# Memory-value product formed by one small product per chunk and head-by-head transposes, and expert gates broadcast through three stacked bf16 parts

A Trainium2 kernel in raw Bass, reviewed for correctness before it was run.

## The reference

~~~python
import numpy as np
import jax
import jax.numpy as jnp
def _softmax(x, axis=-1):
    return jax.nn.softmax(x, axis=axis)
def _gelu(x):
    return jax.nn.gelu(x, approximate=True)
def _silu(x):
    return jax.nn.silu(x)
def _sigmoid(x):
    return jax.nn.sigmoid(x)
def _layernorm(x, axis=-1, eps=1e-05):
    m = jnp.mean(x, axis=axis, keepdims=True)
    v = jnp.var(x, axis=axis, keepdims=True)
    return (x - m) / jnp.sqrt(v + eps)
def _scatter_add(tgt, idx, src, axis=0):
    return tgt.at[idx].add(src)
def _segment_sum(src, seg, n):
    return jax.ops.segment_sum(src, seg, n)
kernel_name = 'mk_prb_d1_jaxref_r8_f4b245'
def setup_inputs(seed: int=0):
    np.random.seed(seed)
    _w = jnp.asarray
    def _L0_attn_setup():
        import jax, jax.numpy as jnp
        import numpy as np
        from jax import lax
        B, N, DIM = (2, 256, 128)
        HEADS, DHEAD = (16, 64)
        NUM_MEM_KV = 16
        SPARSE_TOPK = 64
        INNER = HEADS * DHEAD
        key = jax.random.key(seed)
        ks = jax.random.split(key, 10)
        s = 0.02
        return {'x': jax.random.normal(ks[0], (B, N, DIM), dtype=jnp.float32), 'Wq': jax.random.normal(ks[1], (DIM, INNER), dtype=jnp.float32) * s, 'Wk': jax.random.normal(ks[2], (DIM, INNER), dtype=jnp.float32) * s, 'Wv': jax.random.normal(ks[3], (DIM, INNER), dtype=jnp.float32) * s, 'pre_proj': jax.random.normal(ks[4], (HEADS, HEADS), dtype=jnp.float32), 'post_proj': jax.random.normal(ks[5], (HEADS, HEADS), dtype=jnp.float32), 'mem_k': jax.random.normal(ks[6], (HEADS, NUM_MEM_KV, DHEAD), dtype=jnp.float32), 'mem_v': jax.random.normal(ks[7], (HEADS, NUM_MEM_KV, DHEAD), dtype=jnp.float32), 'Wo': jax.random.normal(ks[8], (INNER, DIM), dtype=jnp.float32) * s, 'bo': jnp.zeros((DIM,), dtype=jnp.float32)}
    _L0_attn_in = _L0_attn_setup()
    def _L0_ffn_setup():
        import jax, jax.numpy as jnp
        import numpy as np
        HIDDEN = 128
        MOE_FF = 64
        SHARED_FF = 352
        NUM_EXPERTS = 16
        TOP_K = 2
        NORM_TOPK = True
        key = jax.random.key(seed)
        ks = jax.random.split(key, 8)
        s = 0.02
        return {'layer_input': jax.random.normal(ks[0], (1, 256, HIDDEN), dtype=jnp.float32), 'gate_w': jax.random.normal(ks[1], (NUM_EXPERTS, HIDDEN), dtype=jnp.float32) * s, 'w_gate_up': jax.random.normal(ks[2], (NUM_EXPERTS, HIDDEN, 2 * MOE_FF), dtype=jnp.float32) * s, 'w_down': jax.random.normal(ks[3], (NUM_EXPERTS, MOE_FF, HIDDEN), dtype=jnp.float32) * s, 'shared_w_gate': jax.random.normal(ks[4], (SHARED_FF, HIDDEN), dtype=jnp.float32) * s, 'shared_w_up': jax.random.normal(ks[5], (SHARED_FF, HIDDEN), dtype=jnp.float32) * s, 'shared_w_down': jax.random.normal(ks[6], (HIDDEN, SHARED_FF), dtype=jnp.float32) * s, 'shared_gate_w': jax.random.normal(ks[7], (1, HIDDEN), dtype=jnp.float32) * s}
    _L0_ffn_in = _L0_ffn_setup()
    _d = {'L0_attn_x': _L0_attn_in['x'], 'L0_attn_Wq': _L0_attn_in['Wq'], 'L0_attn_Wk': _L0_attn_in['Wk'], 'L0_attn_Wv': _L0_attn_in['Wv'], 'L0_attn_pre_proj': _L0_attn_in['pre_proj'], 'L0_attn_post_proj': _L0_attn_in['post_proj'], 'L0_attn_mem_k': _L0_attn_in['mem_k'], 'L0_attn_mem_v': _L0_attn_in['mem_v'], 'L0_attn_Wo': _L0_attn_in['Wo'], 'L0_attn_bo': _L0_attn_in['bo'], 'L0_ffn_gate_w': _L0_ffn_in['gate_w'], 'L0_ffn_w_gate_up': _L0_ffn_in['w_gate_up'], 'L0_ffn_w_down': _L0_ffn_in['w_down'], 'L0_ffn_shared_w_gate': _L0_ffn_in['shared_w_gate'], 'L0_ffn_shared_w_up': _L0_ffn_in['shared_w_up'], 'L0_ffn_shared_w_down': _L0_ffn_in['shared_w_down'], 'L0_ffn_shared_gate_w': _L0_ffn_in['shared_gate_w']}
    _x0 = _d['L0_attn_x']
    _d['L0_attn_x'] = jax.random.normal(jax.random.fold_in(jax.random.key(seed), 1), (1, 2048, 128), dtype=_x0.dtype)
    del _x0
    return _d
def reference(L0_attn_x, L0_attn_Wq, L0_attn_Wk, L0_attn_Wv, L0_attn_pre_proj, L0_attn_post_proj, L0_attn_mem_k, L0_attn_mem_v, L0_attn_Wo, L0_attn_bo, L0_ffn_gate_w, L0_ffn_w_gate_up, L0_ffn_w_down, L0_ffn_shared_w_gate, L0_ffn_shared_w_up, L0_ffn_shared_w_down, L0_ffn_shared_gate_w):
    def _L0_attn_ref(x, Wq, Wk, Wv, pre_proj, post_proj, mem_k, mem_v, Wo, bo):
        import jax, jax.numpy as jnp
        import numpy as np
        from jax import lax
        B, N, DIM = (2, 256, 128)
        HEADS, DHEAD = (16, 64)
        NUM_MEM_KV = 16
        SPARSE_TOPK = 64
        INNER = HEADS * DHEAD
        b, n, _ = x.shape
        h, m, d = mem_k.shape
        scale = d ** (-0.5)
        def split_heads(t):
            return t.reshape(b, n, h, d).transpose(0, 2, 1, 3)
        q = split_heads(x @ Wq)
        k = split_heads(x @ Wk)
        v = split_heads(x @ Wv)
        k = jnp.concatenate([jnp.broadcast_to(mem_k[None], (b, h, m, d)), k], axis=2)
        v = jnp.concatenate([jnp.broadcast_to(mem_v[None], (b, h, m, d)), v], axis=2)
        dots = jnp.einsum('bhid,bhjd->bhij', q, k) * scale
        neg = -jnp.finfo(dots.dtype).max
        dots = jnp.einsum('bhij,hk->bkij', dots, pre_proj)
        j = m + n
        ii = jnp.arange(n)[:, None]
        jj = jnp.arange(j)[None, :]
        causal = jj - m > ii
        dots = jnp.where(causal[None, None], neg, dots)
        top = lax.top_k(dots, SPARSE_TOPK)[0]
        vk = top[..., -1:]
        dots = jnp.where(dots < vk, neg, dots)
        attn = jax.nn.softmax(dots, axis=-1)
        attn = jnp.einsum('bhij,hk->bkij', attn, post_proj)
        out = jnp.einsum('bhij,bhjd->bhid', attn, v)
        out = out.transpose(0, 2, 1, 3).reshape(b, n, h * d)
        return out @ Wo + bo
    def _L0_ffn_ref(layer_input, gate_w, w_gate_up, w_down, shared_w_gate, shared_w_up, shared_w_down, shared_gate_w):
        import jax, jax.numpy as jnp
        import numpy as np
        HIDDEN = 128
        MOE_FF = 64
        SHARED_FF = 352
        NUM_EXPERTS = 16
        TOP_K = 2
        NORM_TOPK = True
        B, S, D = layer_input.shape
        x = layer_input.reshape(-1, D)
        N = x.shape[0]
        shared = jax.nn.silu(x @ shared_w_gate.T) * (x @ shared_w_up.T) @ shared_w_down.T
        shared = shared * jax.nn.sigmoid(x @ shared_gate_w.T)
        logits = x @ gate_w.T
        probs = jax.nn.softmax(logits.astype(jnp.float32), axis=-1)
        rw, sel = jax.lax.top_k(probs, TOP_K)
        if NORM_TOPK:
            rw = rw / rw.sum(axis=-1, keepdims=True)
        rw = rw.astype(x.dtype)
        combine = jnp.zeros((N, NUM_EXPERTS), x.dtype).at[jnp.arange(N)[:, None], sel].set(rw)
        gu = jnp.einsum('nd,edf->nef', x, w_gate_up)
        g, h = jnp.split(gu, 2, axis=-1)
        h = jax.nn.silu(g) * h
        expert_out = jnp.einsum('nef,efd,ne->nd', h, w_down, combine)
        out = expert_out + shared
        return out.reshape(B, S, D)
    x = L0_attn_x
    xn = _layernorm(x, axis=-1)
    x = x + _L0_attn_ref(xn, L0_attn_Wq, L0_attn_Wk, L0_attn_Wv, L0_attn_pre_proj, L0_attn_post_proj, L0_attn_mem_k, L0_attn_mem_v, L0_attn_Wo, L0_attn_bo) + _L0_ffn_ref(xn, L0_ffn_gate_w, L0_ffn_w_gate_up, L0_ffn_w_down, L0_ffn_shared_w_gate, L0_ffn_shared_w_up, L0_ffn_shared_w_down, L0_ffn_shared_gate_w)
    return x
_drawn_inputs = setup_inputs
def setup_inputs(seed=0):
    import zlib
    import numpy as np
    out = dict(_drawn_inputs(seed))
    spreads = {'L0_attn_bo': (0.0, 0.362)}
    factors = {'L0_ffn_gate_w': 8.0,
     'L0_ffn_w_gate_up': 8.0,
     'L0_ffn_w_down': 8.0,
     'L0_ffn_shared_w_gate': 8.0,
     'L0_ffn_shared_w_up': 8.0,
     'L0_ffn_shared_w_down': 8.0,
     'L0_ffn_shared_gate_w': 8.0}
    for name, (base, spread) in spreads.items():
        noise = np.random.default_rng([zlib.crc32(name.encode()), seed]).standard_normal(out[name].shape)
        drawn = base * np.exp(spread * noise) if base else spread * noise
        out[name] = jnp.asarray(drawn.astype(out[name].dtype))
    for name, factor in factors.items():
        out[name] = (out[name] * factor).astype(out[name].dtype)
    return out
~~~

## The kernel before

This version passed the check below.

Parts that the change does not touch are left out, as marked.

~~~python
import math
from contextlib import ExitStack
import concourse.bass as bass
from concourse import mybir
F32 = mybir.dt.float32
BF16 = mybir.dt.bfloat16
I32 = mybir.dt.int32
ALU = mybir.AluOpType
ACT = mybir.ActivationFunctionType
AXX = mybir.AxisListType.X
N = 2048
D = 128
P = 128
NB = N // P
HEADS = 16
DH = 64
MEM = 16
TOPK = 64
NCH = HEADS * DH // P
INNER = HEADS * DH
EXPERTS = 16
FF = 64
SHARED = 352
NPAIR = EXPERTS // 2
SBLK = [(0, 128), (128, 128), (256, 96)]
NJ = NPAIR + len(SBLK)
EPS = 1e-5
SCALE_BITS = 40
DOWN = 2.0 ** -SCALE_BITS
UP = 2.0 ** SCALE_BITS
MASKED = -2.0
LOWEST = -3.0e38
QUADS = NB * 4
WMAX = N + MEM
PIECE = 1024
NBLK = NB + 1
FIRST = 4
ACT_KEEPS = 4 * QUADS // 2
AIM = 60.2
NEAR = 4.1
ROUNDS = 4
NUDGE = 1.0 - 2.0 ** -24
NEXT = 1.0 + 0.75 * 2.0 ** -23
def width(q):
    return P * (q // 4 + 1) + MEM
def pieces(q):
    w = width(q)
    return [(a, min(a + PIECE, w)) for a in range(0, w, PIECE)]
def tpieces(q):
    nb = q // 4 + 2
    return [(a, min(a + 4, nb)) for a in range(0, nb, 4)]
def ring_items():
    items = [("query", 0)]
# ... lines 54 to 82 left out
RING = {item: i for i, item in enumerate(ring_items())}
SMALL = {item: i for i, item in enumerate(small_items())}
TURN = {(u, s): i for i, (u, s, _) in enumerate(search_order())}
STEP = {(u, s): i for i, (u, s) in enumerate((u, s) for u, s, _ in search_order() if s < ROUNDS - 1)}
# ... lines 87 to 90 left out
def build(nc, x, wq, wk, wv, pre, post, mem_k, mem_v, wo, bo, gate_w, w_gu, w_down, s_gate, s_up, s_down,
          s_gw, ident_d, sel_d, cmask_d, nz_d, kap_d, iota_d, out):
    ctx = ExitStack()
    with ctx:
        def sb(name, shape, dt=F32):
            return ctx.enter_context(nc.sbuf_tensor(name, shape, dt))
        def sem(name):
            return ctx.enter_context(nc.semaphore(name))
        S = sb("S", [P, 8, WMAX])
        E = sb("E", [P, 3, WMAX])
        Y = sb("Y", [P, WMAX])
        junk = sb("junk", [P, 2, WMAX], BF16)
        PT = sb("PT", [P, 2, NBLK * P])
        xnT = sb("xnT", [P, N])
        XN = sb("XN", [P, NB, D])
        M = sb("M", [P, HEADS * D])
        PV = sb("PV", [P, HEADS * D])
        MV = sb("MV", [MEM, HEADS * D])
        Kmem = sb("Kmem", [P, HEADS * MEM])
        acc = sb("acc", [P, NB, D])
        QT = sb("QT", [P, 2, 4 * P])
# ... lines 112 to 150 left out
        rinv = sb("rinv", [P, 2, 4])
        memPT = sb("memPT", [MEM, 2, 4, P])
        st = sb("st", [P, 8, NB])
        Sf = S[:, :, :].rearrange("p a b -> p (a b)")
        Ef = E[:, :, :].rearrange("p a b -> p (a b)")
        PTf = PT[:, :, :].rearrange("p a b -> p (a b)")
        wqkv = Sf[:, 0:3 * INNER].rearrange("p (t n) -> p t n", t=3)
        wT = Sf[:, 3072:3072 + 3 * INNER].rearrange("p (t c n) -> p t c n", t=3, c=NCH)
        woS = Sf[:, 6144:7168].rearrange("p (c n) -> p c n", c=NCH)
        memS = Sf[:, 7168:7424].rearrange("p (t n) -> p t n", t=2)
        memT = Sf[:, 7424:7680].rearrange("p (t c m) -> p t c m", t=2, c=NCH)
        preB = Sf[:, 7680:7808].rearrange("p (c k) -> p c k", c=NCH)
        postB = Sf[:, 7808:7936].rearrange("p (c k) -> p c k", c=NCH)
        preS = Sf[0:HEADS, 7936:7952]
        postS = Sf[0:HEADS, 7952:7968]
        postT = Sf[0:HEADS, 7968:7984]
        gateS = Sf[0:EXPERTS + 1, 7984:8112]
        gateT = Sf[:, 8112:8129]
        sel = Sf[0:EXPERTS + 1, 8192:8192 + 9 * P].rearrange("p (c n) -> p c n", c=9)
        wg = Sf[:, 9344:10368].rearrange("p (e f) -> p e f", e=EXPERTS)
        wu = Sf[:, 10368:11392].rearrange("p (e f) -> p e f", e=EXPERTS)
        wd = Sf[:, 11392:12416].rearrange("p (c n) -> p c n", c=NPAIR)
        shS = Sf[:, 12416:12416 + 6 * P].rearrange("p (t b n) -> p t b n", t=2, b=3)
        shT = Sf[:, 13184:13184 + 6 * P].rearrange("p (t b n) -> p t b n", t=2, b=3)
        sdS = Sf[:, 13952:13952 + SHARED]
        sdT = Sf[:, 14304:14304 + 3 * P].rearrange("p (b n) -> p b n", b=3)
        lg = Sf[:, 14688:14688 + NB * 17].rearrange("p (b e) -> p b e", b=NB)
        comb = Sf[:, 14960:14960 + NB * 17].rearrange("p (b e) -> p b e", b=NB)
        rt = Sf[:, 15232:15232 + 4 * NB * EXPERTS].rearrange("p (t b e) -> p t b e", t=4, b=NB)
        scaled = Ef[:, 0:4096].rearrange("p (t k n) -> p t k n", t=2, k=HEADS)
        scaledm = Ef[:, 4096:4608].rearrange("p (t k m) -> p t k m", t=2, k=HEADS)
        bob = Ef[:, 4608:4736]
        H = Ef[:, 0:5632].rearrange("p (j n) -> p j n", j=NJ)
        sg = PTf[:, 0:1024].rearrange("p (t n) -> p t n", t=2)
        su = PTf[:, 1024:2048].rearrange("p (t n) -> p t n", t=2)
        combT = Y[0:EXPERTS + 1, 0:N]
        xsq = PTf[:, 2048:4096].rearrange("p (b d) -> p b d", b=NB)
        R = [ctx.enter_context(nc.psum_tensor(f"R{i}", [P, PIECE], F32)) for i in range(2)]
        T = [ctx.enter_context(nc.psum_tensor(f"T{i}", [P, 512], F32)) for i in range(3)]
        F = T[2]
        Z = ctx.enter_context(nc.psum_tensor("Z", [P, 512], F32))
        x_loaded, consts_loaded, att_loaded, ffn_loaded = (sem(s) for s in (
            "x_loaded", "consts_loaded", "att_loaded", "ffn_loaded"))
        ones_set = sem("ones_set")
        casts_done = sem("casts_done")
        var_ready = sem("var_ready")
        std_ready = sem("std_ready")
        xn_ready = sem("xn_ready")
        tr_full, tr_taken = sem("tr_full"), sem("tr_taken")
        mixB_full, mixB_taken = sem("mixB_full"), sem("mixB_taken")
        scaled_ready, scaled_used = sem("scaled_ready"), sem("scaled_used")
        prod_taken = sem("prod_taken")
        gates_full, comb_ready = sem("gates_full"), sem("comb_ready")
        gates_taken = sem("gates_taken")
        gexp_ready, gexp_done = sem("gexp_ready"), sem("gexp_done")
        ct_full, ct_taken = sem("ct_full"), sem("ct_taken")
        gu_full, gate_read, h_ready = sem("gu_full"), sem("gate_read"), sem("h_ready")
        down_full, down_taken = sem("down_full"), sem("down_taken")
        dve_chain, pool_chain = sem("dve_chain"), sem("pool_chain")
        t_banks_zeroed = sem("t_banks_zeroed")
        ring_full, ring_taken = sem("ring_full"), sem("ring_taken")
        tp_full, tp_taken = sem("tp_full"), sem("tp_taken")
# ... lines 213 to 230 left out
        for t in range(3):
            for c0 in range(0, NCH, 4):
                blocks.append(([(wqkv[:, t, (c0 + i) * P:(c0 + i + 1) * P], P, P) for i in range(4)],
                               wT[:, t, c0:c0 + 4, :].rearrange("p c n -> p (c n)"), P, 512))
        blocks.append(([(memS[:, t, :], P, P) for t in range(2)],
                       memT[:, :, :, :].rearrange("p t c m -> p (t c m)"), P, 256))
        blocks.append(([(postS, HEADS, HEADS)], postT, HEADS, HEADS))
        n_att_tr = len(blocks)
        blocks.append(([(gateS, EXPERTS + 1, P)], gateT, P, EXPERTS + 1))
# ... lines 240 to 250 left out
        def _(sp):
            sp.dma_start(acc[:, :, :], x.rearrange("(b p) d -> p b d", p=P)).then_inc(x_loaded, 16)
            for t, w in enumerate((wq, wk, wv)):
                sp.dma_start(wqkv[:, t, :], w).then_inc(att_loaded, 16)
            sp.dma_start(woS, wo.rearrange("(c p) n -> p c n", p=P)).then_inc(att_loaded, 16)
            sp.dma_start(preS, pre).then_inc(att_loaded, 16)
            sp.dma_start(postS, post).then_inc(att_loaded, 16)
# ... lines 258 to 261 left out
            for b in range(NB):
                sp.wait_ge(rows_ready, b + 1)
                sp.dma_start(out[b * P:(b + 1) * P, :], acc[:, b, :]).then_inc(stored, 16)
            sp.wait_ge(stored, 16 * NB)
        @block.gpsimd
        def _(pool):
            chain = [0]
            def link(ins):
                chain[0] += 1
                ins.then_inc(pool_chain, 1)
                pool.wait_ge(pool_chain, chain[0])
            def beside(ins):
                chain[0] += 1
# ... lines 275 to 279 left out
            nc.gpsimd.memset(prior[:, 1, 1, :], 1.0).then_inc(ones_set, 1)
            pool.wait_ge(ones_set, 5)
            def start(q):
                pool.wait_ge(ring_taken, RING["query", q] + 1)
                if q > FIRST:
                    pool.wait_ge(small_full, SMALL["squares", q - 1] + 1)
                nc.gpsimd.tensor_tensor(sq[:], QT[:, q % 2, :], QT[:, q % 2, :], ALU.mult).then_inc(squares_ready, 1)
            G = nc.gpsimd
            def first_threshold(q):
                b, r = q % 2, q // 4
                pool.wait_ge(small_taken, SMALL["squares", q] + 1)
                link(G.tensor_tensor(sigma[:], sg2[:, b, :], powers[:, 0, :], ALU.pow))
                link(G.tensor_scalar(prior[:, b, 0, :], sigma[:], kap[:, r:r + 1], None, ALU.mult))
                G.tensor_scalar(tg[:, b, 0, 0, :], sigma[:], nz[:, r:r + 1], None, ALU.mult).then_inc(first_ready, 1)
                pool.wait_ge(first_ready, q - FIRST + 1)
            def step(u, s):
                q, c = u // 2, 2 * (u % 2)
                b, c = q % 2, slice(c, c + 2)
                pool.wait_ge(signs_summed, 2 * (TURN[u, s] + 1))
                first = 1 if s < 2 else 0
                d, same = diff[:, max(s - 1, 0), :, c], far[:, 0:1, c].to_broadcast([P, 2, 2])
                if s > 0:
                    beside(G.tensor_tensor(d, tg[:, b, s, :, c], tg[:, b, s - 1, :, c], ALU.subtract))
                link(G.tensor_scalar(miss[:, s, c], tg[:, b, s, 1, c], float(2 * AIM - width(q)), None, ALU.subtract))
                both = miss[:, s:s + 1, c].to_broadcast([P, 2 - first, 2])
                link(G.tensor_tensor(far[:, first:2, c], miss[:, s - 1 + first:s + 1, c], both, ALU.mult))
                link(G.tensor_scalar(far[:, first:2, c], far[:, first:2, c], (2 * NEAR) ** 2, None, ALU.is_gt))
# ... lines 307 to 311 left out
                if s > 0:
                    dg = diff[:, s - 1, 1:2, c].to_broadcast([P, 2, 2])
                    link(G.tensor_tensor(slope[:, :, c], d, dg, ALU.mult))
                    link(G.tensor_tensor(slope[:, :, c], slope[:, :, c], prior[:, b, :, c], ALU.add))
                    beside(G.tensor_tensor(move[:, c], move[:, c], slope[:, 0, c], ALU.mult))
                    link(G.tensor_tensor(inverse_[:, c], slope[:, 1, c], powers[:, 1, c], ALU.pow))
                    m = inverse_[:, c]
                else:
                    pool.wait_ge(pool_chain, chain[0])
                link(G.tensor_tensor(move[:, c], move[:, c], m, ALU.mult))
                if s < ROUNDS - 2:
                    ins = G.tensor_tensor(tg[:, b, s + 1, 0, c], tg[:, b, s, 0, c], move[:, c], ALU.subtract)
                else:
                    link(G.tensor_tensor(raw[:, 0, c], tg[:, b, s, 0, c], move[:, c], ALU.subtract))
                    link(G.tensor_scalar(raw[:, 1, c], raw[:, 0, c], 3.0, None, ALU.mult))
                    link(G.tensor_tensor(raw[:, 2, c], raw[:, 1, c], raw[:, 0, c], ALU.subtract))
                    ins = G.tensor_tensor(tg[:, b, s + 1, 0, c], raw[:, 1, c], raw[:, 2, c], ALU.subtract)
                ins.then_inc(step_ready, 1)
                pool.wait_ge(step_ready, STEP[u, s] + 1)
            def keep_memory(n):
                q, nk = n // 4, n // 16 + 1
                pool.wait_ge(tp_taken, tcount(n))
                pool.wait_ge(mem_kept, n)
                if q >= 2:
                    pool.wait_ge(ring_full, RING["out", q - 2] + 1)
                nc.gpsimd.tensor_copy(memPT[:, q % 2, n % 4, :], PT[0:MEM, n % 2, nk * P:(nk + 1) * P])\
                    .then_inc(mem_kept, 1)
            pool.wait_ge(consts_loaded, 16 * 7)
            for p in range(QUADS + 3):
                for h in range(4):
                    m = 4 * (p - 2) + h
                    if ACT_KEEPS <= m - 2 < 4 * QUADS:
                        keep_memory(m - 2)
                    for u, s in rounds_in(m):
                        if s < ROUNDS - 1:
                            step(u, s)
                    if h == 2 and needs_search(p):
                        first_threshold(p)
                if needs_search(p + 1):
                    start(p + 1)
        @block.scalar
        def _(act):
            for dst, src in ((ident[:], ident_d), (sel, sel_d.rearrange("k (c n) -> k c n", c=9)),
                             (cmask[:], cmask_d), (nz[:], nz_d), (kap[:], kap_d),
                             (iota[:, :, :], iota_d.rearrange("p (h k) -> p h k", h=4))):
                act.dma_start(dst, src).then_inc(consts_loaded, 16)
            act.dma_start(bob, bo.rearrange("(o n) -> o n", o=1).to_broadcast([P, D])).then_inc(consts_loaded, 16)
            act.dma_start(gateS[0:EXPERTS, :], gate_w).then_inc(ffn_loaded, 16)
            act.dma_start(gateS[EXPERTS:EXPERTS + 1, :], s_gw).then_inc(ffn_loaded, 16)
            act.dma_start(wg, w_gu[:, :, 0:FF].rearrange("e d f -> d e f")).then_inc(ffn_loaded, 16)
            act.dma_start(wu, w_gu[:, :, FF:2 * FF].rearrange("e d f -> d e f")).then_inc(ffn_loaded, 16)
            act.dma_start(wd, w_down.rearrange("(c t) f n -> (t f) c n", t=2)).then_inc(ffn_loaded, 16)
# ... lines 364 to 368 left out
            nc.scalar.activation(st[:, 3, :], st[:, 2, :], ACT.Sqrt).then_inc(std_ready, 1)
            for i, (_, dst, rows, cols) in enumerate(blocks):
                act.wait_ge(tr_full, i + 1)
                nc.scalar.activation(dst, T[i % 3][0:rows, 0:cols], ACT.Copy).then_inc(tr_taken, 1)
            for t, dst in enumerate((M, PV)):
                act.wait_ge(scaled_used, NCH * (t + 1))
                nc.scalar.activation(dst[:, 0:PIECE], R[0][:, :], ACT.Copy).then_inc(prod_taken, 1)
            act.wait_ge(gexp_ready, 1)
            nc.scalar.activation(comb[:, :, :], lg[:, :, :], ACT.Exp).then_inc(gexp_done, 1)
            for i in range(4):
                act.wait_ge(ct_full, i + 1)
                nc.scalar.activation(combT[:, i * 512:(i + 1) * 512], T[i % 2][0:EXPERTS + 1, :], ACT.Copy)\
                    .then_inc(ct_taken, 1)
            for k in range(4 * NJ):
                m = SBLK[k % NJ - NPAIR][1] if k % NJ >= NPAIR else P
                act.wait_ge(gu_full, k + 1)
                if k >= 2:
                    act.wait_ge(h_ready, 2 * (k - 1))
                nc.scalar.activation(sg[0:m, k % 2, :], R[k % 2][0:m, 0:512], ACT.Silu).then_inc(gate_read, 1)
            k_sign = 0
            act.wait_ge(down_taken, 4)
# ... lines 390 to 397 left out
            def take_transposed(n):
# ... lines 399 to 403 left out
                for i, (a, b) in enumerate(tpieces(q)):
                    act.wait_ge(tp_full, base + i + 1)
                    nc.scalar.activation(PT[:, n % 2, a * P:b * P], T[(base + i) % 2][:, 0:(b - a) * P], ACT.Copy)\
                        .then_inc(tp_taken, 1)
            def keep_memory(n):
                q, nk = n // 4, n // 16 + 1
                act.wait_ge(tp_taken, tcount(n))
                if q >= 2:
                    act.wait_ge(ring_full, RING["out", q - 2] + 1)
                nc.scalar.activation(memPT[:, q % 2, n % 4, :], PT[0:MEM, n % 2, nk * P:(nk + 1) * P], ACT.Copy)\
                    .then_inc(mem_kept, 1)
            def take_z(q):
                act.wait_ge(z_done, 4 * (q + 1))
                if q >= 1:
                    act.wait_ge(ring_full, RING["out", q - 1] + 1)
                nc.scalar.activation(zst[:], Z[:, :], ACT.Copy).then_inc(z_taken, 1)
            def signs(u, s):
                nonlocal k_sign
# ... lines 422 to 451 left out
        def _(dve):
# ... lines 453 to 457 left out
            V = nc.vector
            def bc(ap, n):
                return ap.rearrange("p (k o) -> p k o", o=1).to_broadcast([ap.shape[0], ap.shape[1], n])
            dve.wait_ge(x_loaded, 16)
            link(V.tensor_reduce(st[:, 0, :], acc[:, :, :], AXX, ALU.add))
            link(V.tensor_scalar(st[:, 0, :], st[:, 0, :], 1.0 / D, None, ALU.mult))
            link(V.tensor_tensor(XN[:, :, :], acc[:, :, :], bc(st[:, 0, :], D), ALU.subtract))
            link(V.tensor_tensor(xsq, XN[:, :, :], XN[:, :, :], ALU.mult))
            link(V.tensor_reduce(st[:, 1, :], xsq, AXX, ALU.add))
            V.tensor_scalar(st[:, 2, :], st[:, 1, :], 1.0 / D, EPS, ALU.mult, ALU.add).then_inc(var_ready, 1)
            dve.wait_ge(std_ready, 1)
            link(V.reciprocal(st[:, 4, :], st[:, 3, :]))
            link(V.tensor_tensor(st[:, 5, :], st[:, 4, :], st[:, 4, :], ALU.mult))
            link(V.tensor_tensor(st[:, 5, :], st[:, 5, :], st[:, 2, :], ALU.mult))
            link(V.tensor_scalar(st[:, 5, :], st[:, 5, :], -0.5, 1.5, ALU.mult, ALU.add))
            link(V.tensor_tensor(st[:, 4, :], st[:, 4, :], st[:, 5, :], ALU.mult))
            V.tensor_tensor(XN[:, :, :], XN[:, :, :], bc(st[:, 4, :], D), ALU.mult).then_inc(xn_ready, 1)
            dve.wait_ge(consts_loaded, 16 * 7)
            V.tensor_copy(identb[:], ident[:]).then_inc(casts_done, 1)
            V.tensor_copy(cmaskb[:], cmask[:]).then_inc(casts_done, 1)
            bo_rep = bob.rearrange("p (o d) -> p o d", o=1).to_broadcast([P, NB, D])
            link(V.tensor_tensor(acc[:, :, :], acc[:, :, :], bo_rep, ALU.add))
            dve.wait_ge(mixB_full, 1)
            link(V.tensor_scalar(preB.rearrange("p c k -> p (c k)"), R[0][:, 0:P], DH ** -0.5 * DOWN, None, ALU.mult))
            link(V.tensor_copy(postB.rearrange("p c k -> p (c k)"), R[0][:, P:2 * P]))
            for t in range(2):
                B = preB if t == 0 else postB
                for c in range(NCH):
                    k = NCH * t + c
                    if k >= 2:
                        dve.wait_ge(scaled_used, k - 1)
                    src = wT[:, 1, c, :] if t == 0 else woS[:, c, :]
                    if t == 0:
                        dve.wait_ge(tr_taken, n_att_tr)
                        V.tensor_tensor(scaledm[:, k % 2, :, :], bc(B[:, c, :], MEM),
                                        memT[:, 0, c, :].rearrange("p (o m) -> p o m", o=1).to_broadcast([P, HEADS, MEM]),
                                        ALU.mult).then_inc(scaled_ready, 1)
                    else:
                        dve.wait_ge(att_loaded, 16 * 22)
                    V.tensor_tensor(scaled[:, k % 2, :, :], bc(B[:, c, :], D),
                                    src.rearrange("p (o n) -> p o n", o=1).to_broadcast([P, HEADS, D]),
                                    ALU.mult).then_inc(scaled_ready, 1)
                dve.wait_ge(scaled_used, NCH * (t + 1))
                if t == 0:
                    link(V.tensor_copy(M[:, PIECE:], R[1][:, :]))
                    link(V.tensor_copy(Kmem[:], T[0][:, 0:HEADS * MEM]))
                else:
                    link(V.tensor_copy(PV[:, PIECE:], R[1][:, :]))
                    for i in range(3):
                        link(V.tensor_copy(MV[:, i * 512:(i + 1) * 512], T[i][0:MEM, :]))
                    link(V.tensor_copy(MV[:, 1536:2048], Z[0:MEM, :]))
                dve.sem_inc(prod_taken, 1)
            dve.wait_ge(gates_full, 1)
            link(V.tensor_copy(lg[:, :, :], T[0][:, 0:NB * 17].rearrange("p (b e) -> p b e", b=NB)))
            dve.sem_inc(gates_taken, 1)
            lo16, down = lg[:, :, 0:EXPERTS], rt[:, 3, :, :]
            index = rt[:, 2, :, :]
            m1, m2 = st[:, 0, :], st[:, 1, :]
            for e in range(EXPERTS):
                link(V.memset(index[:, :, e:e + 1], float(EXPERTS - e)))
            for t, m in ((0, m1), (1, m2)):
                left = lo16 if t == 0 else down
                link(V.tensor_reduce(m, left, AXX, ALU.max))
                link(V.tensor_tensor(rt[:, t, :, :], left, bc(m, EXPERTS), ALU.is_equal))
                link(V.tensor_tensor(rt[:, t, :, :], rt[:, t, :, :], index, ALU.mult))
                link(V.tensor_reduce(st[:, 2, :], rt[:, t, :, :], AXX, ALU.max))
                link(V.tensor_tensor(rt[:, t, :, :], index, bc(st[:, 2, :], EXPERTS), ALU.is_equal))
                if t == 0:
                    link(V.scalar_tensor_tensor(out=down, in0=rt[:, 0, :, :], scalar=LOWEST, in1=lo16,
                                                op0=ALU.mult, op1=ALU.add))
            link(V.tensor_tensor(rt[:, 0, :, :], rt[:, 0, :, :], rt[:, 1, :, :], ALU.add))
            link(V.tensor_tensor(lo16, lo16, bc(m1, EXPERTS), ALU.subtract))
            V.tensor_scalar(lg[:, :, 16:17], lg[:, :, 16:17], -1.0, None, ALU.mult).then_inc(gexp_ready, 1)
            dve.wait_ge(gexp_done, 1)
            ce = comb[:, :, 0:EXPERTS]
            link(V.tensor_tensor(ce, ce, rt[:, 0, :, :], ALU.mult))
            link(V.tensor_reduce(st[:, 2, :], ce, AXX, ALU.add))
            link(V.reciprocal(st[:, 3, :], st[:, 2, :]))
            link(V.tensor_tensor(ce, ce, bc(st[:, 3, :], EXPERTS), ALU.mult))
            link(V.tensor_scalar(comb[:, :, 16:17], comb[:, :, 16:17], 1.0, None, ALU.add))
            V.reciprocal(comb[:, :, 16:17], comb[:, :, 16:17]).then_inc(comb_ready, 1)
            for c in range(4):
                for j in range(NJ):
                    k = NJ * c + j
                    m = SBLK[j - NPAIR][1] if j >= NPAIR else P
                    dve.wait_ge(gate_read, k + 1)
                    if c >= 1:
                        dve.wait_ge(down_full, c)
                    V.tensor_tensor(su[0:m, k % 2, :], sg[0:m, k % 2, :], R[k % 2][0:m, 512:1024], ALU.mult)\
                        .then_inc(h_ready, 1)
# ... lines 548 to 555 left out
            def general(n, target, link_):
                wd_ = width(n // 4)
                src = S[:, n % 8, 0:wd_]
                for i in range(TOPK // 8):
                    link_(V.max(t8[:], src))
                    if i < TOPK // 8 - 1:
                        link_(V.match_replace(out=Y[:, 0:wd_], in_to_replace=t8[:], in_values=src, imm_value=LOWEST))
                        src = Y[:, 0:wd_]
                link_(V.tensor_copy(target, t8[:, 7:8]))
            def take_scores(n):
# ... lines 566 to 620 left out
            def rank_offsets(u):
                q, c = u // 2, slice(2 * (u % 2), 2 * (u % 2) + 2)
                dve.wait_ge(rank_steps, 6 * (u - 2 * FIRST) + 1)
                for i, centre in enumerate((4.0, 8.0)):
                    V.tensor_scalar(off[:, i, :], rank[:, c], centre, None, ALU.subtract).then_inc(rank_steps, 1)
                V.tensor_tensor(hot[:, q % 2, c, :], iota[:, c, :], bc(rank[:, c], 17), ALU.subtract)\
                    .then_inc(rank_steps, 1)
# ... lines 628 to 696 left out
            def inverse(q):
                dve.wait_ge(probs_ready, 4 * (q + 1))
                V.reciprocal(rinv[:, q % 2, :], rsum[:, 4 * (q % 2):4 * (q % 2) + 4]).then_inc(inverted, 1)
            def add_out(q, h):
                k = RING["out", q]
# ... lines 702 to 754 left out
                        take_squares(p)
                    if not search and 0 <= m < 4 * QUADS:
                        general(m, thr[:, m % 8:m % 8 + 1], link)
                    if h == 3 and 0 <= p - 3:
                        for i in range(4):
                            add_out(p - 3, i)
        @block.tensor
        def _(pe):
            mm, tr = nc.tensor.matmul, nc.tensor.transpose
            pe.wait_ge(consts_loaded, 16 * 7)
            for i, (parts, _, _, _) in enumerate(blocks):
                if i == 0:
                    pe.wait_ge(att_loaded, 16 * 22)
                if i == n_att_tr:
                    pe.wait_ge(ffn_loaded, 16 * 12)
                if i == n_w_tr:
                    pe.wait_ge(xn_ready, 1)
                if i >= 3:
                    pe.wait_ge(tr_taken, i - 2)
                at = 0
                for src, rows, cols in parts:
                    last = tr(T[i % 3][0:cols, at:at + rows], src, ident[0:rows, 0:rows])
                    at += rows
                last.then_inc(tr_full, 1)
            pe.wait_ge(tr_taken, n_att_tr)
            for t, m in enumerate((preS, postT)):
                for c in range(NCH):
                    last = mm(R[0][:, t * P + c * 16:t * P + (c + 1) * 16], sel[0:HEADS, c, :], m, start=True, stop=True)
            last.then_inc(mixB_full, 1)
            pe.wait_ge(tr_taken, n_tr)
            ready = 0
            for t in range(2):
                if t == 1:
                    pe.wait_ge(prod_taken, 2)
                for c in range(NCH):
                    k = NCH * t + c
                    ready += 2 if t == 0 else 1
                    pe.wait_ge(scaled_ready, ready)
                    lhs = wT[:, 0, c, :] if t == 0 else wT[:, 2, c, :]
                    for i in range(4):
                        last = mm(R[i // 2][:, (i % 2) * 512:(i % 2 + 1) * 512], lhs,
                                  scaled[:, k % 2, 4 * i:4 * i + 4, :].rearrange("p k n -> p (k n)"),
                                  start=(c == 0), stop=(c == NCH - 1))
                    if t == 0:
                        last = mm(T[0][:, 0:HEADS * MEM], lhs, scaledm[:, k % 2, :, :].rearrange("p k m -> p (k m)"),
                                  start=(c == 0), stop=(c == NCH - 1))
                    else:
                        for i in range(4):
                            bank = T[i] if i < 3 else Z
                            last = mm(bank[0:MEM, :], memT[:, 1, c, :],
                                      scaled[:, k % 2, 4 * i:4 * i + 4, :].rearrange("p k n -> p (k n)"),
                                      start=(c == 0), stop=(c == NCH - 1))
                    last.then_inc(scaled_used, 1)
            pe.wait_ge(prod_taken, 4)
            for b in range(NB):
                last = mm(T[0][:, 17 * b:17 * (b + 1)], xnT[:, b * P:(b + 1) * P], gateT, start=True, stop=True)
            last.then_inc(gates_full, 1)
            pe.wait_ge(comb_ready, 1)
            pe.wait_ge(gates_taken, 1)
            for i in range(4):
                if i >= 2:
                    pe.wait_ge(ct_taken, i - 1)
                for b in range(4):
                    last = tr(T[i % 2][0:17, b * P:(b + 1) * P], comb[:, 4 * i + b, :], ident[:, :])
                last.then_inc(ct_full, 1)
            pe.wait_ge(ct_taken, 4)
            for c in range(4):
                cols = xnT[:, c * 512:(c + 1) * 512]
                for j in range(NJ):
                    k = NJ * c + j
                    if j < NPAIR:
                        m = P
                        lg_, lu_ = (a[:, 2 * j:2 * j + 2, :].rearrange("p e f -> p (e f)") for a in (wg, wu))
                        ls_ = sel[0:17, j, :]
                    else:
                        a0, m = SBLK[j - NPAIR]
                        lg_, lu_ = (shT[:, t, j - NPAIR, 0:m] for t in range(2))
                        ls_ = sel[0:17, NPAIR, 0:m]
                    if k >= 2:
                        pe.wait_ge(h_ready, 2 * (k - 1))
                    mm(R[k % 2][0:m, 0:512], lg_, cols, start=True, stop=True)
                    mm(R[k % 2][0:m, 512:1024], lu_, cols, start=True, stop=True)
                    mm(T[k % 2][0:m, :], ls_, combT[:, c * 512:(c + 1) * 512], start=True, stop=True)\
                        .then_inc(gu_full, 1)
                pe.wait_ge(h_ready, 2 * NJ * (c + 1))
                if c >= 1:
                    pe.wait_ge(down_taken, c)
                for b in range(4):
                    for j in range(NJ):
                        m = SBLK[j - NPAIR][1] if j >= NPAIR else P
                        rhs = wd[:, j, :] if j < NPAIR else sdT[0:m, j - NPAIR, :]
                        last = mm(Z[:, b * D:(b + 1) * D], H[0:m, j, b * P:(b + 1) * P], rhs,
                                  start=(j == 0), stop=(j == NJ - 1))
                last.then_inc(down_full, 1)
            pe.wait_ge(down_taken, 4)
            pe.wait_ge(t_banks_zeroed, 3)
            pe.wait_ge(casts_done, 2)
            pe.wait_ge(ones_set, 1)
            def slot(item):
                k = RING[item]
                if k >= 2:
                    pe.wait_ge(ring_taken, k - 1)
                return R[k % 2]
            def queries(q):
                r, ps = q // 4, slot(("query", q))
                for h in range(4):
                    k = 4 * (q % 4) + h
                    last = mm(ps[:, h * P:(h + 1) * P], M[:, k * D:(k + 1) * D], xnT[:, r * P:(r + 1) * P],
                              start=True, stop=True)
                last.then_inc(ring_full, 1)
            def small_slot(item):
                if SMALL[item] > 0:
                    pe.wait_ge(small_taken, SMALL[item])
            def squares(q):
                small_slot(("squares", q))
                pe.wait_ge(squares_ready, q - FIRST + 1)
                for h in range(4):
                    last = mm(F[:, h:h + 1], sq[:, h * P:(h + 1) * P], ones[:, 0:1], start=True, stop=True)
                last.then_inc(small_full, 1)
            def failures(u):
                small_slot(("failures", u))
                pe.wait_ge(fails_ready, 2 * (u - 2 * FIRST + 1))
                mm(F[0:1, 0:4], ones[:, 0:1], fail[:, u % 2, :], start=True, stop=True)
                for h in range(2):
                    last = mm(F[0:1, 4:5], ones[:, 0:1], fail[:, u % 2, h:h + 1], start=(h == 0), stop=(h == 1))
                last.then_inc(small_full, 1)
            def scores(n):
                q, r, h = n // 4, n // 16, n % 4
# ... lines 883 to 885 left out
                for i, (a, b) in enumerate(pieces(q)):
                    ps = slot(("score", n, i))
                    for s in range(a, b, 512):
# ... lines 889 to 896 left out
                        if e > keys:
                            k = n % 16
                            last = mm(ps[:, keys - a:e - a], xnT[:, r * P:(r + 1) * P], Kmem[:, k * MEM:(k + 1) * MEM],
                                      start=True, stop=True)
                    last.then_inc(ring_full, 1)
            def transposes(n, first, end):
                q = n // 4
# ... lines 904 to 907 left out
                for i, (a, b) in list(enumerate(tpieces(q)))[first:end]:
                    if base + i >= 2:
                        pe.wait_ge(tp_taken, base + i - 1)
                    for j in range(a, b):
                        cols = P if j < nk else MEM
                        last = tr(T[(base + i) % 2][0:cols, (j - a) * P:(j - a + 1) * P],
                                  E[:, n % 3, j * P:j * P + cols], ident[:])
                    last.then_inc(tp_full, 1)
            def values(n):
                q, h = n // 4, n % 4
# ... lines 918 to 921 left out
                for j in range(nk):
                    last = mm(Z[:, h * P:(h + 1) * P], XN[:, j, :], PT[:, n % 2, j * P:(j + 1) * P],
                              start=(j == 0), stop=(j == nk - 1))
                last.then_inc(z_done, 1)
            def project(q):
                ps = slot(("out", q))
                pe.wait_ge(z_taken, q + 1)
                pe.wait_ge(mem_kept, 4 * (q + 1))
                for h in range(4):
# ... lines 931 to 933 left out
                    last = mm(ps[:, h * D:(h + 1) * D], memPT[:, q % 2, h, :], MV[:, k * D:(k + 1) * D],
                              start=False, stop=True)
                last.then_inc(ring_full, 1)
            queries(0)
            for p in range(QUADS + 3):
# ... lines 939 to 960 left out
_INS = ["L0_attn_x", "L0_attn_Wq", "L0_attn_Wk", "L0_attn_Wv", "L0_attn_pre_proj", "L0_attn_post_proj",
# ... lines 962 to 964 left out
def shape_tables():
# ... lines 966 to 988 left out
    return {"ident": np.eye(P, dtype=np.float32), "sel": sel.reshape(EXPERTS + 1, 9 * P), "cmask": cmask,
            "nz": np.ascontiguousarray(-z.reshape(NB, P).T).astype(np.float32),
            "kap": np.ascontiguousarray(kap.reshape(NB, P).T).astype(np.float32),
            "iota": np.tile(np.arange(17, dtype=np.float32), (P, 4))}
def kernel(**inputs):
# ... lines 994 to 1000 left out
    args = [nc.dram_tensor(k, v.shape, mybir.dt.from_np(v.dtype), kind="ExternalInput").ap()
            for k, v in arrays.items()]
    out = nc.dram_tensor("out_y", (N, D), F32, kind="ExternalOutput").ap()
# ... lines 1004 to 1007 left out
~~~

## The change

The set-up phase spends fewer and cheaper matmul passes. The memory-value table MV now comes from one small product per chunk, `woS` against `scaledm`, accumulated as mvT in `T[0]`, then turned head by head with sixteen PE transposes. The expert gates are split exactly into three bf16 parts that are stacked to 51 rows after a transpose. A bf16 selector repeated three times then broadcasts and re-sums them in one bf16 matmul, replacing an fp32 one.

~~~diff
--- before.py
+++ after.py
@@ -40,8 +40,9 @@
 NEAR = 4.1
 ROUNDS = 4
 NUDGE = 1.0 - 2.0 ** -24
 NEXT = 1.0 + 0.75 * 2.0 ** -23
+PARTS = 3 * (EXPERTS + 1)
 def width(q):
     return P * (q // 4 + 1) + MEM
 def pieces(q):
     w = width(q)
@@ -165,9 +166,9 @@
         postS = Sf[0:HEADS, 7952:7968]
         postT = Sf[0:HEADS, 7968:7984]
         gateS = Sf[0:EXPERTS + 1, 7984:8112]
         gateT = Sf[:, 8112:8129]
-        sel = Sf[0:EXPERTS + 1, 8192:8192 + 9 * P].rearrange("p (c n) -> p c n", c=9)
+        sel = Sf[0:PARTS, 8192:8192 + 9 * P].rearrange("p (c n) -> p c n", c=9)
         wg = Sf[:, 9344:10368].rearrange("p (e f) -> p e f", e=EXPERTS)
         wu = Sf[:, 10368:11392].rearrange("p (e f) -> p e f", e=EXPERTS)
         wd = Sf[:, 11392:12416].rearrange("p (c n) -> p c n", c=NPAIR)
         shS = Sf[:, 12416:12416 + 6 * P].rearrange("p (t b n) -> p t b n", t=2, b=3)
@@ -178,13 +179,17 @@
         comb = Sf[:, 14960:14960 + NB * 17].rearrange("p (b e) -> p b e", b=NB)
         rt = Sf[:, 15232:15232 + 4 * NB * EXPERTS].rearrange("p (t b e) -> p t b e", t=4, b=NB)
         scaled = Ef[:, 0:4096].rearrange("p (t k n) -> p t k n", t=2, k=HEADS)
         scaledm = Ef[:, 4096:4608].rearrange("p (t k m) -> p t k m", t=2, k=HEADS)
+        mvT = Ef[:, 4736:4992]
         bob = Ef[:, 4608:4736]
         H = Ef[:, 0:5632].rearrange("p (j n) -> p j n", j=NJ)
         sg = PTf[:, 0:1024].rearrange("p (t n) -> p t n", t=2)
         su = PTf[:, 1024:2048].rearrange("p (t n) -> p t n", t=2)
-        combT = Y[0:EXPERTS + 1, 0:N]
+        parts3 = PTf[:, 2176:2176 + NB * PARTS].rearrange("p (b e) -> p b e", b=NB)
+        partb = junk[:, 0, 0:NB * 17].rearrange("p (b e) -> p b e", b=NB)
+        selb = junk[0:PARTS, 0, 512:512 + 9 * P].rearrange("p (c n) -> p c n", c=9)
+        combT = junk[0:PARTS, 1, 0:N]
         xsq = PTf[:, 2048:4096].rearrange("p (b d) -> p b d", b=NB)
         R = [ctx.enter_context(nc.psum_tensor(f"R{i}", [P, PIECE], F32)) for i in range(2)]
         T = [ctx.enter_context(nc.psum_tensor(f"T{i}", [P, 512], F32)) for i in range(3)]
         F = T[2]
@@ -199,8 +204,9 @@
         tr_full, tr_taken = sem("tr_full"), sem("tr_taken")
         mixB_full, mixB_taken = sem("mixB_full"), sem("mixB_taken")
         scaled_ready, scaled_used = sem("scaled_ready"), sem("scaled_used")
         prod_taken = sem("prod_taken")
+        mvT_ready, mv_full = sem("mvT_ready"), sem("mv_full")
         gates_full, comb_ready = sem("gates_full"), sem("comb_ready")
         gates_taken = sem("gates_taken")
         gexp_ready, gexp_done = sem("gexp_ready"), sem("gexp_done")
         ct_full, ct_taken = sem("ct_full"), sem("ct_taken")
@@ -335,9 +341,9 @@
                 if q >= 2:
                     pool.wait_ge(ring_full, RING["out", q - 2] + 1)
                 nc.gpsimd.tensor_copy(memPT[:, q % 2, n % 4, :], PT[0:MEM, n % 2, nk * P:(nk + 1) * P])\
                     .then_inc(mem_kept, 1)
-            pool.wait_ge(consts_loaded, 16 * 7)
+            pool.wait_ge(consts_loaded, 16 * 9)
             for p in range(QUADS + 3):
                 for h in range(4):
                     m = 4 * (p - 2) + h
                     if ACT_KEEPS <= m - 2 < 4 * QUADS:
@@ -350,9 +356,12 @@
                 if needs_search(p + 1):
                     start(p + 1)
         @block.scalar
         def _(act):
-            for dst, src in ((ident[:], ident_d), (sel, sel_d.rearrange("k (c n) -> k c n", c=9)),
+            sel_src = sel_d.rearrange("k (c n) -> k c n", c=9)
+            for i in range(3):
+                act.dma_start(sel[17 * i:17 * (i + 1)], sel_src).then_inc(consts_loaded, 16)
+            for dst, src in ((ident[:], ident_d),
                              (cmask[:], cmask_d), (nz[:], nz_d), (kap[:], kap_d),
                              (iota[:, :, :], iota_d.rearrange("p (h k) -> p h k", h=4))):
                 act.dma_start(dst, src).then_inc(consts_loaded, 16)
             act.dma_start(bob, bo.rearrange("(o n) -> o n", o=1).to_broadcast([P, D])).then_inc(consts_loaded, 16)
@@ -376,9 +385,9 @@
             act.wait_ge(gexp_ready, 1)
             nc.scalar.activation(comb[:, :, :], lg[:, :, :], ACT.Exp).then_inc(gexp_done, 1)
             for i in range(4):
                 act.wait_ge(ct_full, i + 1)
-                nc.scalar.activation(combT[:, i * 512:(i + 1) * 512], T[i % 2][0:EXPERTS + 1, :], ACT.Copy)\
+                nc.scalar.activation(combT[:, i * 512:(i + 1) * 512], T[i % 2][0:PARTS, :], ACT.Copy)\
                     .then_inc(ct_taken, 1)
             for k in range(4 * NJ):
                 m = SBLK[k % NJ - NPAIR][1] if k % NJ >= NPAIR else P
                 act.wait_ge(gu_full, k + 1)
@@ -471,11 +480,12 @@
             link(V.tensor_tensor(st[:, 5, :], st[:, 5, :], st[:, 2, :], ALU.mult))
             link(V.tensor_scalar(st[:, 5, :], st[:, 5, :], -0.5, 1.5, ALU.mult, ALU.add))
             link(V.tensor_tensor(st[:, 4, :], st[:, 4, :], st[:, 5, :], ALU.mult))
             V.tensor_tensor(XN[:, :, :], XN[:, :, :], bc(st[:, 4, :], D), ALU.mult).then_inc(xn_ready, 1)
-            dve.wait_ge(consts_loaded, 16 * 7)
+            dve.wait_ge(consts_loaded, 16 * 9)
             V.tensor_copy(identb[:], ident[:]).then_inc(casts_done, 1)
             V.tensor_copy(cmaskb[:], cmask[:]).then_inc(casts_done, 1)
+            V.tensor_copy(selb, sel).then_inc(casts_done, 1)
             bo_rep = bob.rearrange("p (o d) -> p o d", o=1).to_broadcast([P, NB, D])
             link(V.tensor_tensor(acc[:, :, :], acc[:, :, :], bo_rep, ALU.add))
             dve.wait_ge(mixB_full, 1)
             link(V.tensor_scalar(preB.rearrange("p c k -> p (c k)"), R[0][:, 0:P], DH ** -0.5 * DOWN, None, ALU.mult))
@@ -488,22 +498,24 @@
                         dve.wait_ge(scaled_used, k - 1)
                     src = wT[:, 1, c, :] if t == 0 else woS[:, c, :]
                     if t == 0:
                         dve.wait_ge(tr_taken, n_att_tr)
-                        V.tensor_tensor(scaledm[:, k % 2, :, :], bc(B[:, c, :], MEM),
-                                        memT[:, 0, c, :].rearrange("p (o m) -> p o m", o=1).to_broadcast([P, HEADS, MEM]),
-                                        ALU.mult).then_inc(scaled_ready, 1)
                     else:
                         dve.wait_ge(att_loaded, 16 * 22)
+                    V.tensor_tensor(scaledm[:, k % 2, :, :], bc(B[:, c, :], MEM),
+                                    memT[:, t, c, :].rearrange("p (o m) -> p o m", o=1).to_broadcast([P, HEADS, MEM]),
+                                    ALU.mult).then_inc(scaled_ready, 1)
                     V.tensor_tensor(scaled[:, k % 2, :, :], bc(B[:, c, :], D),
                                     src.rearrange("p (o n) -> p o n", o=1).to_broadcast([P, HEADS, D]),
                                     ALU.mult).then_inc(scaled_ready, 1)
                 dve.wait_ge(scaled_used, NCH * (t + 1))
                 if t == 0:
                     link(V.tensor_copy(M[:, PIECE:], R[1][:, :]))
                     link(V.tensor_copy(Kmem[:], T[0][:, 0:HEADS * MEM]))
                 else:
+                    V.tensor_copy(mvT, T[0][:, 0:HEADS * MEM]).then_inc(mvT_ready, 1)
                     link(V.tensor_copy(PV[:, PIECE:], R[1][:, :]))
+                    dve.wait_ge(mv_full, 1)
                     for i in range(3):
                         link(V.tensor_copy(MV[:, i * 512:(i + 1) * 512], T[i][0:MEM, :]))
                     link(V.tensor_copy(MV[:, 1536:2048], Z[0:MEM, :]))
                 dve.sem_inc(prod_taken, 1)
@@ -534,9 +546,16 @@
             link(V.tensor_reduce(st[:, 2, :], ce, AXX, ALU.add))
             link(V.reciprocal(st[:, 3, :], st[:, 2, :]))
             link(V.tensor_tensor(ce, ce, bc(st[:, 3, :], EXPERTS), ALU.mult))
             link(V.tensor_scalar(comb[:, :, 16:17], comb[:, :, 16:17], 1.0, None, ALU.add))
-            V.reciprocal(comb[:, :, 16:17], comb[:, :, 16:17]).then_inc(comb_ready, 1)
+            link(V.reciprocal(comb[:, :, 16:17], comb[:, :, 16:17]))
+            for i in range(3):
+                part = parts3[:, :, 17 * i:17 * (i + 1)]
+                link(V.tensor_copy(partb, comb[:, :, :]))
+                link(V.tensor_copy(part, partb))
+                if i < 2:
+                    link(V.tensor_tensor(comb[:, :, :], comb[:, :, :], part, ALU.subtract))
+            dve.sem_inc(comb_ready, 1)
             for c in range(4):
                 for j in range(NJ):
                     k = NJ * c + j
                     m = SBLK[j - NPAIR][1] if j >= NPAIR else P
@@ -760,9 +779,9 @@
                             add_out(p - 3, i)
         @block.tensor
         def _(pe):
             mm, tr = nc.tensor.matmul, nc.tensor.transpose
-            pe.wait_ge(consts_loaded, 16 * 7)
+            pe.wait_ge(consts_loaded, 16 * 9)
             for i, (parts, _, _, _) in enumerate(blocks):
                 if i == 0:
                     pe.wait_ge(att_loaded, 16 * 22)
                 if i == n_att_tr:
@@ -787,25 +806,24 @@
                 if t == 1:
                     pe.wait_ge(prod_taken, 2)
                 for c in range(NCH):
                     k = NCH * t + c
-                    ready += 2 if t == 0 else 1
+                    ready += 2
                     pe.wait_ge(scaled_ready, ready)
                     lhs = wT[:, 0, c, :] if t == 0 else wT[:, 2, c, :]
                     for i in range(4):
                         last = mm(R[i // 2][:, (i % 2) * 512:(i % 2 + 1) * 512], lhs,
                                   scaled[:, k % 2, 4 * i:4 * i + 4, :].rearrange("p k n -> p (k n)"),
                                   start=(c == 0), stop=(c == NCH - 1))
-                    if t == 0:
-                        last = mm(T[0][:, 0:HEADS * MEM], lhs, scaledm[:, k % 2, :, :].rearrange("p k m -> p (k m)"),
-                                  start=(c == 0), stop=(c == NCH - 1))
-                    else:
-                        for i in range(4):
-                            bank = T[i] if i < 3 else Z
-                            last = mm(bank[0:MEM, :], memT[:, 1, c, :],
-                                      scaled[:, k % 2, 4 * i:4 * i + 4, :].rearrange("p k n -> p (k n)"),
-                                      start=(c == 0), stop=(c == NCH - 1))
+                    last = mm(T[0][:, 0:HEADS * MEM], lhs if t == 0 else woS[:, c, :],
+                              scaledm[:, k % 2, :, :].rearrange("p k m -> p (k m)"),
+                              start=(c == 0), stop=(c == NCH - 1))
                     last.then_inc(scaled_used, 1)
+            pe.wait_ge(mvT_ready, 1)
+            for h in range(HEADS):
+                bank = T[h // 4] if h < 12 else Z
+                last = tr(bank[0:MEM, h % 4 * P:(h % 4 + 1) * P], mvT[:, h * MEM:(h + 1) * MEM], ident[:, :])
+            last.then_inc(mv_full, 1)
             pe.wait_ge(prod_taken, 4)
             for b in range(NB):
                 last = mm(T[0][:, 17 * b:17 * (b + 1)], xnT[:, b * P:(b + 1) * P], gateT, start=True, stop=True)
             last.then_inc(gates_full, 1)
@@ -814,9 +832,9 @@
             for i in range(4):
                 if i >= 2:
                     pe.wait_ge(ct_taken, i - 1)
                 for b in range(4):
-                    last = tr(T[i % 2][0:17, b * P:(b + 1) * P], comb[:, 4 * i + b, :], ident[:, :])
+                    last = tr(T[i % 2][0:PARTS, b * P:(b + 1) * P], parts3[:, 4 * i + b, :], ident[:, :])
                 last.then_inc(ct_full, 1)
             pe.wait_ge(ct_taken, 4)
             for c in range(4):
                 cols = xnT[:, c * 512:(c + 1) * 512]
@@ -824,13 +842,13 @@
                     k = NJ * c + j
                     if j < NPAIR:
                         m = P
                         lg_, lu_ = (a[:, 2 * j:2 * j + 2, :].rearrange("p e f -> p (e f)") for a in (wg, wu))
-                        ls_ = sel[0:17, j, :]
+                        ls_ = selb[:, j, :]
                     else:
                         a0, m = SBLK[j - NPAIR]
                         lg_, lu_ = (shT[:, t, j - NPAIR, 0:m] for t in range(2))
-                        ls_ = sel[0:17, NPAIR, 0:m]
+                        ls_ = selb[:, NPAIR, 0:m]
                     if k >= 2:
                         pe.wait_ge(h_ready, 2 * (k - 1))
                     mm(R[k % 2][0:m, 0:512], lg_, cols, start=True, stop=True)
                     mm(R[k % 2][0:m, 512:1024], lu_, cols, start=True, stop=True)
@@ -847,9 +865,9 @@
                                   start=(j == 0), stop=(j == NJ - 1))
                 last.then_inc(down_full, 1)
             pe.wait_ge(down_taken, 4)
             pe.wait_ge(t_banks_zeroed, 3)
-            pe.wait_ge(casts_done, 2)
+            pe.wait_ge(casts_done, 3)
             pe.wait_ge(ones_set, 1)
             def slot(item):
                 k = RING[item]
                 if k >= 2:
~~~

## The check

The check is the build for the chip, then a run in the instruction-level simulator with its race detector on. The run must end, and the outputs must be finite and agree with the reference within bounds. The ways it can end:

A. it passes
B. a data race: two accesses to the same memory (SBUF, PSUM or DRAM) that nothing orders, a PSUM bank conflict among them
C. a semaphore race: a wait that different increments can meet, or an increment or clear that is not ordered with a wait and can change what the wait sees
D. deadlock or hang: instructions wait on each other for ever, whether the build finds the cycle, the simulator stops, or the run times out
E. NaN or inf turns up in an output or on the way
F. wrong values: finite, but they differ from the reference by more than the check allows
G. a read of memory that was never written or still holds another tile's data, or an access out of bounds
H. the build refuses the kernel: no space, an operand or instruction that the hardware rules do not allow, or a check of the builder such as low-precision accumulation
I. the chip stops the program with an error

## The review, before the run

**Least trusted: who orders `selb`.** DVE writes it with `V.tensor_copy(selb, sel).then_inc(casts_done, 1)`. PE reads it in the gate/up loop, but `pe.wait_ge(casts_done, 3)` stands after that loop.
- An order must therefore come from later DVE signals. The cast precedes every `scaled_ready` increment on DVE, and PE waits for all 32 of them. PE also waits on `mvT_ready` before any read of `selb`.
- This holds if a later DVE completion implies the earlier ones. The Trainium skill's TensorE page calls the VectorE queue strict FIFO.
- The kernel already leans on in-order completion. PE signals whole groups through `last.then_inc`, and `pe.wait_ge(ones_set, 1)` takes the first of five Pool increments.
- This read has no direct wait.

**MV path, values.** Before, MV[m,(k,n)] summed memT·postB·woS over c and p. Now `scaledm` holds postB·memT with `t=1`, and the lhs is `woS[:, c, :]`, giving mvT[n,(k,m)]. Head h goes to `T[h // 4]`, or Z from 12 up, at column `h % 4 * P`. That matches `MV[:, i*512:(i+1)*512]`.

**MV path, ordering.**
- `scaled_ready` gets two increments per trip in both passes, and PE adds 2 for each of 16 trips.
- The double buffer is guarded by `dve.wait_ge(scaled_used, k - 1)`.
- `T[0]` is restarted at t=1 only after `prod_taken` 2, which follows the linked Kmem copy.
- DVE reads `T[0]` after `scaled_used` 16, and PE overwrites it only after `mvT_ready`.
- DVE reads the four banks after `mv_full`; PE moves on at `prod_taken` 4. There is no cycle, because `mvT_ready` is raised before DVE waits on `mv_full`.
- T[1] and T[2] were last read by ACT, covered by `tr_taken, n_tr`.

**mvT storage.** Columns 4736–4992 of E lie after bob (ends 4736) and outside `scaledm` (ends 4608). H overlaps them, but DVE has passed `mv_full` long before writing H.

**Constants.** Three selector loads, five others and bob make nine, so 144. All visible waits changed to `16 * 9`. Sel columns 8192–9344 on partitions 17–50 are otherwise unused. mixB still reads `sel[0:HEADS, ...]`, the first copy.

**Junk and PT reuse.**
- In junk row 0, `partb` takes columns 0–272 and `selb` 512–1664. `combT` takes row 1, 2048 of 2064.
- ACT reaches its search phase, the expected user of junk, only after `act.wait_ge(down_taken, 4)`, which follows PE's last read.
- `parts3` takes 2176–2992 of PT's 4352 columns, clear of sg and su (end 2048). xsq overlaps it but is dead.

**Gate parts.** Every dependent DVE operation is linked: round, widen, subtract. `dve.sem_inc(comb_ready, 1)` follows the last link. Three bf16 roundings cover about 24 significant bits, so the three parts re-sum to the fp32 gate to within rounding. ACT's bf16 copy of the transposed parts is exact, since they are already bf16 values.

**Shapes and hardware rules.**
- The transpose [128,51] → [51,128] writes fp32 PSUM in rows 0–50, and ACT copies the same rows.
- The matmul has K=51 with both operands bf16 from partition 0 and fp32 output. Only DMAs start at partitions 17 and 34.
- Selector rows are 0/1 in all three copies, so the product is hi+mid+lo of one gate. Row 16 repeats likewise for the shared blocks.
- `sel[17 * i:17 * (i + 1)]` indexes only the first of three dims, a small builder risk.

**Uninitialised reads.** All 51 rows of `selb` and `combT`, and all of `parts3`, are written in full before use. Y no longer holds `combT`; `general` writes Y before reading it.

**PSUM groups.** `T[0][:, 0:256]` starts at c=0 with no other group open in its bank. The transposes accumulate nothing. T[0] and T[1] alternate under `ct_taken` as before.

Chances: A 0.84, B 0.08, C 0.01, D 0.01, E 0.01, F 0.02, G 0.01, H 0.02, I 0.00.

Forecast: A.

## The result

The version passed the check.

## Which parts matter

Each of these was run through the same check:

- the change without its part at lines 354 to 478 (from `for dst, src in ((ident[:], ident_d), (sel, sel_d.rearrange("k (c n) -`) of the kernel before: was refused by the build ("AssertionError: in_.size() = 19584, out.size() = 58752 in_.shape = (17, 9, 128), out.shape = (51, 9, 128) /   line 1018, in kernel: build(nc, *args, out) /   line 358, in build: @block.scalar")
- the change without its part at lines 492 to 538 (from `V.tensor_tensor(scaledm[:, k % 2, :, :], bc(B[:, c, :], MEM),`) of the kernel before: deadlocked ("DeadlockException: Deadlock detected! / simulate(): machine quiescent with 54 timeline(s) still parked — deadlock: /   core 0 I-118: parked on SemWait { wait: SyncWait { sync_type: semaphore, id: 134, ant_name: Some("ring_taken"), wait_mode: sem_ge_imm, wait_value: Some(18), wait_reg: None }, receive_overhead_ns: 35 }")
- the change without its part at lines 764 to 808 (from `pe.wait_ge(consts_loaded, 16 * 7)`) of the kernel before: failed with a semaphore race ("SemaphoreRace: PE (I-43193) waits for semaphore $101 consts_loaded >= 112, which can be met by Activation (I-8790) (incremented it to 16), Activation (I-8791) (incremented it to 32), Activation (I-8792) (incremented it to 48), Activation (I-8793) (incremented it to 64), Activation (I-8794) (incremented it to 80), Activation (I-8795) (incremented it to 96), Activation (I-8796) (incremented it to 112) and also by Activation (I-8792) (incremented it to 48), Activation (I-8793) (incremented it to 64), Activation (I-8794) (incremented it to 80), Activation (I")

## Why

**Constant loads: counts and shapes.** The selector is now 51 rows, filled by three DMAs: `act.dma_start(sel[17 * i:17 * (i + 1)], sel_src).then_inc(consts_loaded, 16)`. Three selector loads, five other tables and `bob` make nine DMAs, so the full count is 144. Pool, DVE and PE all wait for `16 * 9`. Two runs confirm this place:
- Without the part at 354 to 478, the single selector DMA meets the wider tile. The build refuses it with `in_.shape = (17, 9, 128), out.shape = (51, 9, 128)`.
- Without the part at 764 to 808, PE keeps 112. The race detector reports that `consts_loaded >= 112` can be met by different sets of increments. Only the full count proves that every table has landed.

**`scaled_ready` in both passes.** DVE now raises it twice per trip for t=0 and t=1, and PE adds two in each of 16 trips, ending at 32.

The run without the part at 492 to 538 deadlocked, and counting explains it:
- The first pass leaves `scaled_ready` at 16. DVE would then raise it once per trip: 17 at k=8, 18 at k=9, and 19 at k=10 (after `scaled_used` 9).
- In code order, DVE's k=11 trip first waits for `scaled_used` 10 and only then raises `scaled_ready` to 20.
- PE's second trip of the second pass first waits for `scaled_ready` 20 and only then raises `scaled_used` to 10. Each waits for the other.

The message prints only a later victim, parked on `ring_taken`. The pair above is counted from the code. That part also holds `mvT_ready` and the gate split, whose own necessity no run shows separately.

**MV banks.** PE accumulates mvT in `T[0]`, and DVE copies it after `scaled_used` reaches 16. PE overwrites `T[0]` only after `pe.wait_ge(mvT_ready, 1)`. DVE copies MV out of the T banks and Z only after `dve.wait_ge(mv_full, 1)`, and PE reuses them after `prod_taken` 4. DVE raises `mvT_ready` before it waits on `mv_full`, so there is no cycle. With `mvT_ready` dropped, the transposes could overwrite `T[0]` during the copy; not run.

**Gate values.** `partb` rounds to bf16, `part` widens it again, and the subtraction leaves the remainder. Three roundings cover a 24-bit significand. The three selector copies then add the parts in fp32. Each step is linked, because the next one reads its result; `dve.sem_inc(comb_ready, 1)` comes after the last link. Stopping at one part would leave only bf16 gates; not run.

**`selb`.** `pe.wait_ge(casts_done, 3)` stands after the gate/up loop that reads `selb`, so it does not protect that read. The cast precedes every `scaled_ready` increment, `mvT_ready` and `comb_ready` on DVE, and PE has waited for all of these. The pass shows that the race detector accepts this order.

**Storage.** `parts3` (2176–2992) lies clear of `sg` and `su`, which end at 2048. `mvT` starts where `bob` ends, at 4736, and H overwrites it only after `mv_full`. `partb`, `selb` and `combT` occupy disjoint parts of `junk`.

**Not settled.** No run isolates the `selb` order, the number of parts or the `junk` aliasing. The size of the numerical margin is not shown either.

## On a chip

The `selb` read rests on later DVE completions implying earlier ones. The Trainium skill's "TensorE: Matmul & The Clock Gate" calls the VectorE queue strict first-in first-out, but nothing shown measures this access on silicon. No chip run is shown, so numbers, timing and this order there remain open.

## The review in hindsight

The forecast was right. The steps that decided it were counts: "nine, so 144", and "two increments per trip in both passes, and PE adds 2 for each of 16 trips". Two of the three runs with parts left out failed where those counts stop matching, one as a semaphore race and one as a deadlock; the third was refused over a DMA's shape.

The review rightly saw that `casts_done` does not protect `selb` and looked for the order in later DVE signals. One step is thin. To support in-order completion on DVE it cited PE's `last.then_inc` and a wait on Pool's `ones_set`, which are habits of other engines. The stronger ground was the DVE queue order it also named, and the pass agrees with it. The builder doubt about `sel[17 * i:17 * (i + 1)]` was small and did not come true.

## What to carry to other kernels

When one load is split into several, recompute the full semaphore count and change every wait on it: a wait left at the old total can be met by different DMAs. When a producer's increments per trip change, step producer and consumer through the double buffer until the totals meet or stall. When a tile gains rows, check the shape of every DMA that fills it.
